# A change to a kernel

A Trainium2 kernel in Tile for eight cores. Each change is traced through the code before it is run; then its result is given, and at the end why.

## The inputs

From the reference program:

~~~python
kernel_name = 'mk_recurrent_d1_jaxref_r4_c8fdad'
~~~

The reference program's inputs, by name, type and shape, before any split over the cores:

~~~text
L0_attn_x: bfloat16 [4, 1024, 256]
L0_attn_w_qkv: bfloat16 [768, 256]
L0_attn_w_out: bfloat16 [256, 256]
L0_ffn_wqkv: bfloat16 [2, 256, 1536]
L0_ffn_q_scale: bfloat16 [2, 64]
L0_ffn_k_scale: bfloat16 [2, 64]
L0_ffn_wo: bfloat16 [2, 512, 256]
L0_ffn_ln_g: bfloat16 [2, 256]
L0_ffn_ln_b: bfloat16 [2, 256]
L0_ffn_w1: bfloat16 [2, 256, 1364]
L0_ffn_b1: bfloat16 [2, 1364]
L0_ffn_w2: bfloat16 [2, 682, 256]
L0_ffn_b2: bfloat16 [2, 256]
~~~

## The kernel

This version passes the check below.

~~~python
import numpy as np
import ml_dtypes
from concourse import mybir
import concourse.bass as bass
from contextlib import ExitStack
BF = mybir.dt.bfloat16
F32 = mybir.dt.float32
H16 = mybir.dt.float16
A = mybir.AluOpType
F = mybir.ActivationFunctionType
HID = 682
NEG = -1e20
CH = [(0, 128), (128, 128), (256, 128), (384, 128), (512, 128), (640, 42)]
def input_shard_spec():
    return {"L0_attn_x": (("core_a", "core_b"), None, None)}
def _pack(c, dt):
    off, o, parts = {}, 0, []
    for k, v in c.items():
        off[k] = (o, v.shape[1])
        parts.append(v)
        o += v.shape[1]
    return np.concatenate(parts, 1).astype(dt), off
def _consts():
    p = np.arange(128)
    col = np.arange(128)
    c = {"ident": np.eye(128)}
    perm = np.zeros((128, 256))
    for sw in range(2):
        for hh in range(2):
            for cc in range(4):
                for s in range(2):
                    for f in range(8):
                        perm[hh * 64 + cc * 16 + s * 8 + f, sw * 128 + hh * 64 + (s ^ sw) * 32 + cc * 8 + f] = 1.0
    c["perm"] = perm
    c["rep"] = (p[:, None] == col[None, :] % 32) * 1.0
    for qk in range(2):
        for hg in range(2):
            c[f"ssq{qk}{hg}"] = (col[None, :] // 8 == 8 * qk + 4 * hg + p[:, None] // 32) * 1.0
            c[f"bc{qk}{hg}"] = (p[:, None] == 8 * (8 * qk + 4 * hg + col[None, :] // 32)) * 1.0
    early = c
    c = {}
    for k in range(4):
        g = np.zeros((128, 135))
        b = np.zeros((128, 128))
        w = np.zeros((128, 128))
        for cc in range(4):
            g[32 * cc + 16, 8 * (4 * k + cc) + 7] = 1.0
            b[8 * (4 * k + cc):8 * (4 * k + cc) + 8, 32 * cc:32 * cc + 16] = 1.0
            hl = (cc % 2) * 4 + 2 * (k % 2) + cc // 2
            for d in range(16):
                w[hl * 16 + d, 32 * cc + d] = 1.0
        c[f"gden{k}"] = g
        c[f"gbc{k}"] = b
        if k < 2:
            c[f"wpad{k}"] = w
    for kd in range(2):
        m = np.full((128, 256), -1.0 / 256)
        m[p, kd * 128 + p] += 1.0
        c[f"cen{kd}"] = m
    c["oct"] = (p[:, None] % 8 == np.arange(256)[None, :] // 32) * 1.0
    c["ones256"] = np.full((128, 128), 1.0 / 256)
    late = c
    t = np.arange(-128, 512)
    f = p % 32
    inv = 1.0 / 10000.0 ** (2.0 * f / 64)
    ang = t[None, :] * inv[:, None]
    base = (2.0 * f + 0.4 * 64) / (1.4 * 64)
    sc = base[:, None] ** ((t[None, :] - 192) / 64.0)
    tl = {"lqc": (8.0 * np.cos(ang) * sc)[:, 128:], "lqs": (8.0 * np.sin(ang) * sc)[:, 128:],
          "lkc": np.cos(ang) / sc, "lks": np.sin(ang) / sc}
    f8 = p % 8
    inv8 = 1.0 / 10000.0 ** (f8 / 8.0)
    sg = np.where((p // 32) % 2 == 1, 1.0, -1.0)
    def tab(t):
        ang = t[None, :] * inv8[:, None]
        return [np.cos(ang), sg[:, None] * np.sin(ang)]
    gtab, sm = [], []
    for h in range(2):
        gtab.append(np.concatenate(tab(np.arange(512)) + tab(np.arange(-512, 0) if h else np.arange(512, 1024)), 1))
        gm = (((p % 32) // 8)[:, None] == np.arange(4)[None, :]) * 1.0
        one = lambda v: np.full((128, 1), v)
        sm.append(np.concatenate([one(float(h)), gm, one(1e-5), one(-30.0), one(15 * np.log(2.0)), one(-15.0),
                                  one(15 * np.log(2.0) + np.log(16.0)), one(0.0), np.zeros((128, 5))], 1))
    bf = ml_dtypes.bfloat16
    j, i = p[:, None], col[None, :]
    prev, own = np.where(i <= j, 0.0, NEG), np.where(i >= j, 0.0, NEG)
    none = np.full((128, 128), NEG)
    safe = {"mask": np.concatenate([prev, own, prev, own], 1), "maskq": np.concatenate([prev.T, own.T], 1)}
    sh = [np.concatenate([prev if h else none, own, prev, own, prev.T if h else none, own.T], 1) for h in range(2)]
    return (_pack(safe, bf), np.concatenate(sh, 0).astype(bf), _pack(early, bf), _pack(late, bf), _pack(tl, np.float16), np.concatenate(gtab, 0).astype(np.float16),
            np.concatenate(sm, 0).astype(np.float32))
def kernel(tc, ins, outs):
    nc = tc.nc
    class Ordered:
        def __init__(self, eng):
            self.eng = eng
        def __getattr__(self, name):
            f = getattr(self.eng, name)
            def call(*a, **k):
                r = f(*a, **k)
                tc.keep_in_program_order(r)
                return r
            return call
    V, S, G, T = Ordered(nc.vector), Ordered(nc.scalar), Ordered(nc.gpsimd), Ordered(nc.tensor)
    (safe_c, soff), safe_h, (early, eoff), (late, loff), (tl, toff), gtab, sm = _consts()
    safe_d = nc.inline_tensor(safe_c, name="csafe")
    safeh_d = nc.inline_tensor(safe_h, name="csafeh")
    early_d = nc.inline_tensor(early, name="cearly")
    late_d = nc.inline_tensor(late, name="clate")
    tl_d = nc.inline_tensor(tl, name="ctab")
    gt_d = nc.inline_tensor(gtab, name="cgtab")
    sm_d = nc.inline_tensor(sm, name="csmall")
    x = ins["L0_attn_x"][0]
    out = outs[0].rearrange("b l d -> (b l) d")
    groups = [list(range(8))]
    pid = nc.partition_id()
    half = pid % 2
    vpid = nc.vector.partition_id()
    slot = (vpid // 2) * 2
    def run(safe, flag):
        es = ExitStack()
        sb = es.enter_context(tc.sbuf_pool(name="sb", bufs=1))
        wk = es.enter_context(tc.sbuf_pool(name="wk", bufs=2)); w0 = es.enter_context(tc.sbuf_pool(name="w0", bufs=1))
        pp = es.enter_context(tc.sbuf_pool(name="pp", bufs=4))
        p4 = es.enter_context(tc.sbuf_pool(name="p4", bufs=4))
        gk = es.enter_context(tc.sbuf_pool(name="gk", bufs=1 if safe else 2))
        pS = es.enter_context(tc.psum_pool(name="pS", bufs=2))
        pA = es.enter_context(tc.psum_pool(name="pA", bufs=1))
        pM = es.enter_context(tc.psum_pool(name="pM", bufs=3))
        def mm(name="mm", shape=(128, 512), dt=F32):
            return pM.tile(list(shape), dt, name=name, tag="mm")
        S.preload_act_table_set("natural_log_exp_and_others")
        es.enter_context(nc.allow_non_contiguous_dma("tiny parameter vectors"))
        ld = nc.sync.dma_start
        xt = sb.tile([128, 8, 256], BF, name="xt")
        ld(out=xt[:, 4:8, :], in_=x[bass.ds(half * 512, 512), :].rearrange("(a p) d -> p a d", p=128))
        ld(out=xt[:, 0:4, :], in_=x[bass.ds(512 - half * 512, 512), :].rearrange("(a p) d -> p a d", p=128))
        sm_t = sb.tile([128, 16], F32, name="smt")
        ld(out=sm_t[:], in_=sm_d[bass.ds(half * 128, 128), :])
        ce = sb.tile([128, early.shape[1]], BF, name="ce")
        ld(out=ce[:], in_=early_d[:, :])
        wqkv, wvl, wo, w1, w2 = [], [], [], [], []
        def load_qkv(l):
            t = p4.tile([128, 2, 1024], BF, name=f"wqkr{l}", tag="k4")
            ld(out=t[:], in_=ins["L0_ffn_wqkv"][l].rearrange("(k p) e -> p k e", p=128)[:, :, 0:1024])
            wqkv.append(t)
            t = sb.tile([128, 2, 512], BF, name=f"wv{l}")
            ld(out=t[:], in_=ins["L0_ffn_wqkv"][l].rearrange("(k p) e -> p k e", p=128)[:, :, 1024:1536])
            wvl.append(t)
        def load_ffn(l):
            t = sb.tile([128, 4, 256], BF, name=f"wo{l}")
            ld(out=t[:], in_=ins["L0_ffn_wo"][l].rearrange("(k p) e -> p k e", p=128))
            wo.append(t)
            t = sb.tile([128, 2, 2 * HID], BF, name=f"w1{l}")
            ld(out=t[:], in_=ins["L0_ffn_w1"][l].rearrange("(k p) e -> p k e", p=128))
            w1.append(t)
            t = sb.tile([128, 6, 256], BF, name=f"w2{l}")
            ld(out=t[:, 0:5, :], in_=ins["L0_ffn_w2"][l][0:640].rearrange("(k p) e -> p k e", p=128))
            ld(out=t[0:42, 5, :], in_=ins["L0_ffn_w2"][l][640:682])
            w2.append(t)
        load_qkv(0)
        qs32 = sb.tile([32, 2, 2, 2], BF, name="qs32")
        ld(out=qs32[:, 0], in_=ins["L0_ffn_q_scale"].rearrange("l (s f) -> f l s", f=32))
        ld(out=qs32[:, 1], in_=ins["L0_ffn_k_scale"].rearrange("l (s f) -> f l s", f=32))
        ct = sb.tile([128, tl.shape[1]], H16, name="ct")
        ld(out=ct[:], in_=tl_d[:, :])
        wg = ins["L0_attn_w_qkv"]
        wst = p4.tile([128, 6, 256], BF, name="wst", tag="k4")
        ld(out=wst[:], in_=wg.rearrange("(a p) d -> p a d", p=128))
        gt_t = sb.tile([128, 2048], H16, name="gtt", tag="gs")
        ld(out=gt_t[:], in_=gt_d[bass.ds(half * 128, 128), :])
        cl_t = sb.tile([128, late.shape[1]], BF, name="clt")
        ld(out=cl_t[:], in_=late_d[:, :])
        load_ffn(0)
        lgb = sb.tile([128, 2, 2, 2], BF, name="lgb")
        ld(out=lgb[:, 0], in_=ins["L0_ffn_ln_g"].rearrange("l (k p) -> p l k", p=128))
        ld(out=lgb[:, 1], in_=ins["L0_ffn_ln_b"].rearrange("l (k p) -> p l k", p=128))
        b1t = sb.tile([128, 4, 6], BF, name="b1t")
        b1v = ins["L0_ffn_b1"].rearrange("l (a h) -> (l a) h", a=2)
        for a in range(4):
            ld(out=b1t[:, a, 0:5], in_=b1v[a, 0:640].rearrange("(k p) -> p k", p=128))
        ld(out=b1t[0:42, :, 5], in_=b1v[:, 640:682].rearrange("a p -> p a"))
        b2t = sb.tile([128, 2, 2], BF, name="b2t")
        ld(out=b2t[:], in_=ins["L0_ffn_b2"].rearrange("l (k p) -> p l k", p=128))
        load_qkv(1)
        load_ffn(1)
        wos = sb.tile([128, 2, 256], BF, name="wos")
        ld(out=wos[:], in_=ins["L0_attn_w_out"].rearrange("(a p) d -> p a d", p=128))
        b2r = sb.tile([1, 256], BF, name="b2r")
        ld(out=b2r[:], in_=ins["L0_ffn_b2"][1:2, :])
        hflag = sm_t[:, 0:1]
        czero = sm_t[:, 10:11]
        eps, cg, cln, cl, clk = (sm_t[:, k:k + 1] for k in (5, 6, 7, 8, 9))
        if safe:
            sc_t = sb.tile([128, safe_c.shape[1]], BF, name="sct")
            ld(out=sc_t[:], in_=safe_d[:, :])
            sh_t = sb.tile([128, 768], BF, name="sht")
            ld(out=sh_t[:], in_=safeh_d[bass.ds(half * 128, 128), :])
        def C(n):
            for tt, of in ((ce, eoff), (cl_t, loff), (ct, toff)) + (((sc_t, soff),) if safe else ()):
                if n in of:
                    o, w = of[n]
                    return tt[:, o:o + w]
        ident = C("ident")
        wqkp = []
        def permute_qk(l, engs):
            t = sb.tile([128, 2, 2, 4, 128], BF, name=f"wqkp{l}", tag="wqkp")
            for qk in range(2):
                for kd in range(2):
                    for s in range(2):
                        engs[qk].tensor_copy(t[:, kd, qk].rearrange("p (hg s) (c f) -> p s hg c f", s=2, f=32)[:, s],
                                             wqkv[l][:, kd, qk * 512:qk * 512 + 512].rearrange("p (hg c s f) -> p s hg c f", c=4, s=2, f=32)[:, s])
            wqkp.append(t)
        def warm(n):
            t = mm("warm")
            for _ in range(n):
                T.matmul(t[:], ident, ce[:, 0:512], start=True, stop=True)
        def ecopy(eng, out_, in_):
            if eng is S:
                S.activation(out_, in_, F.Copy)
            else:
                eng.tensor_copy(out_, in_)
        st = sb.tile([128, 8, 6], F32, name="st")
        mv = sb.tile([128, 8, 2], F32, name="mv")
        rs = sb.tile([128, 8], F32, name="rs")
        xn = p4.tile([128, 8, 256], H16, name="xn", tag="k4")
        xnT = sb.tile([128, 2, 1024], H16, name="xnT", tag="xg")
        identh = sb.tile([128, 128], H16, name="identh")
        vt = sb.tile([128, 5, 8, 66], H16, name="vt")
        gV = sb.tile([128, 8, 16, 32], H16, name="gV")
        G.memset(vt[:, 1:5, :, 64:66], 1.0)
        G.tensor_copy(vt[:, 0, :, 64:66], hflag.unsqueeze(1).to_broadcast([128, 8, 2]))
        XF0 = sb.tile([128, 2, 642], H16, name="XF0", tag="XF")
        def norm_stats(hb):
            for a in range(4 * hb, 4 * hb + 4):
                V.bn_stats(st[:, a, :], xt[:, a, :])
                V.bn_aggr(mv[:, a, :], st[:, a, :])
            sl = slice(4 * hb, 4 * hb + 4)
            S.activation(rs[:, sl], mv[:, sl, 1], F.Ln, bias=eps)
            S.activation(rs[:, sl], rs[:, sl], F.Exp, scale=-0.5)
        def norm_apply(hb):
            for a in range(4 * hb, 4 * hb + 4):
                V.tensor_scalar(out=xn[:, a, :], in0=xt[:, a, :], scalar1=mv[:, a, 0:1], scalar2=rs[:, a:a + 1],
                                op0=A.subtract, op1=A.mult)
        def norm_turn(hb):
            for kd in range(2):
                pt = mm("xtp", (128, 512), H16)
                for a in range(4):
                    T.transpose(pt[:, a * 128:a * 128 + 128], xn[:, 4 * hb + a, kd * 128:kd * 128 + 128], identh[:])
                if hb:
                    V.tensor_copy(XF0[:, kd, 129:641], pt[:])
                else:
                    V.tensor_scalar(out=XF0[:, kd, 0:129], in0=pt[:, 383:512], scalar1=hflag, scalar2=None, op0=A.mult)
                S.activation(xnT[:, kd, 512 * hb:512 * hb + 512], pt[:], F.Copy)
        warm(10)
        V.tensor_copy(identh[:], ident)
        norm_stats(1)
        norm_apply(1)
        permute_qk(0, (G, V))
        norm_turn(1)
        norm_stats(0)
        rp = mm("repp", (128, 8))
        T.matmul(rp[:], C("rep")[0:32], qs32[:].rearrange("p a b c -> p (a b c)"), start=True, stop=True)
        qskf = sb.tile([128, 2, 2, 2], F32, name="qskf")
        V.tensor_copy(qskf[:].rearrange("p a b c -> p (a b c)"), rp[:])
        qskn = sb.tile([128, 2, 2, 2], F32, name="qskn")
        V.tensor_scalar(out=qskn[:], in0=qskf[:], scalar1=-1.0, scalar2=None, op0=A.mult)
        tabs_l = {}
        def prep(l, qk):
            cn, sn, w_ = (("lqc", "lqs", 512), ("lkc", "lks", 640))[qk]
            tb = sb.tile([128, 4, w_], H16, name=f"tab{l}{qk}", tag=f"tab{qk}")
            s1, s2, n2 = qskf[:, qk, l, 0:1], qskf[:, qk, l, 1:2], qskn[:, qk, l, 1:2]
            for k, (src, sc) in enumerate(((cn, s1), (cn, s2), (sn, s1), (sn, n2))):
                V.tensor_scalar(out=tb[:, k, :], in0=C(src), scalar1=sc, scalar2=None, op0=A.mult)
            tabs_l[l, qk] = tb
        lgf = sb.tile([128, 2, 2, 2], F32, name="lgf")
        b2f = sb.tile([128, 2, 2], F32, name="b2f")
        b1f = sb.tile([128, 4, 6], F32, name="b1f")
        def small():
            G.tensor_copy(lgf[:], lgb[:])
            G.tensor_copy(b2f[:], b2t[:])
            G.tensor_copy(b1f[:, :, 0:5], b1t[:, :, 0:5])
            G.tensor_copy(b1f[0:42, :, 5:6], b1t[0:42, :, 5:6])
        def exchange(src, n, name):
            ev = p4.tile([128, 8, n], H16, name=f"ev{name}", tag="k4") if n > 64 else sb.tile([128, 8, n], H16, name=f"ev{name}")
            with tc.collective(replica_groups=groups, shared_outs=[ev[:]], sems=1) as cc:
                (recv,) = cc.sems
                cc.remote_dma_broadcast_einops(ev[:], src, remote_sem=recv, repeat="R p f -> S p R f")
                cc.wait_inc(recv, 16, acquire=[ev[:]])
            return ev
        gQ = sb.tile([128, 2, 4, 512], H16, name="gQ")
        gK = sb.tile([128, 2, 1024], H16, name="gK")
        wqT = sb.tile([128, 2, 2, 2, 2, 128], BF, name="wqT")
        wvT = sb.tile([128, 2, 256], BF, name="wvT")
        def gproj(th, ch, qk):
            tabs = [gt_t[:, (2 * (1 - th) + k) * 512:(2 * (1 - th) + k) * 512 + 512] for k in range(2)]
            eng = G if qk and not ch and not th else V
            ts = []
            for sw in range(2):
                p = mm("gp2")
                for kd in range(2):
                    T.matmul(p[:], wqT[:, kd, qk, ch, sw, :], xnT[:, kd, 512 * th:512 * th + 512], start=(kd == 0), stop=(kd == 1))
                r = gk.tile([128, 512], H16, name=f"gr{sw}")
                ecopy(S, r[:], p[:])
                t = gk.tile([128, 512], H16, name=f"gt{sw}")
                eng.tensor_tensor(out=t[:], in0=r[:], in1=tabs[sw], op=A.mult)
                ts.append(t)
            if qk:
                eng.tensor_tensor(out=gK[:, ch, 512 * th:512 * th + 512], in0=ts[0][:], in1=ts[1][:], op=A.add)
            else:
                t = gk.tile([128, 512], H16, name="gq", tag="gr0")
                V.tensor_tensor(out=t[:], in0=ts[0][:], in1=ts[1][:], op=A.add)
                def masks(cs, eng):
                    for c in cs:
                        eng.tensor_scalar(out=gQ[:, ch, c, :], in0=t[:], scalar1=sm_t[:, 1 + c:2 + c], scalar2=None, op0=A.mult)
                masks((0, 1) if ch == 0 else range(4), G)
                return lambda: masks((2, 3), V)
        def gval(a):
            p = mm("gv")
            for b in range(2):
                for kd in range(2):
                    T.matmul(p[:, b * 256:b * 256 + 256], xnT[:, kd, (a + b) * 128:(a + b) * 128 + 128], wvT[:, kd, :], start=(kd == 0), stop=(kd == 1))
            ecopy(S, gV[:, a:a + 2, :, 0:16], p[:].rearrange("p (b h d) -> p b h d", b=2, d=16))
        def wq_prep(kd):
            for qk in (1, 0):
                pt = mm("wqp")
                for ch in range(2):
                    T.matmul(pt[:, ch * 256:ch * 256 + 256], wst[:, 2 * qk + ch, kd * 128:kd * 128 + 128], C("perm"), start=True, stop=True)
                ecopy(S, wqT[:, kd, qk].rearrange("p a b c -> p (a b c)"), pt[:])
            pt = mm("wvp", (128, 256), BF)
            for a in range(2):
                T.transpose(pt[:, a * 128:a * 128 + 128], wst[:, 4 + a, kd * 128:kd * 128 + 128], ident)
            ecopy(S, wvT[:, kd, :], pt[:])
        late_w = sb.tile([128, 1536], BF, name="late_w")
        woN = late_w[:, 0:512].rearrange("p (a b) -> p a b", a=2)
        woT = late_w[:, 512:1536].rearrange("p (a b) -> p a b", a=4)
        gOn = sb.tile([128, 4, 512], H16, name="gOn")
        dens = sb.tile([128, 128], F32, name="dens")
        def wo_turn():
            pt = mm("woT", (128, 2, 256), BF)
            for ch in range(2):
                for a in range(2):
                    T.transpose(pt[:, ch, a * 128:a * 128 + 128], wos[:, a, ch * 128:ch * 128 + 128], ident)
            V.tensor_copy(woN, pt[:])
        def wo_spread():
            for ch in range(2):
                pt = mm("woP")
                for g in range(2):
                    T.matmul(pt[:, g * 256:g * 256 + 256], C(f"wpad{g}"), woN[:, ch, :], start=True, stop=True)
                V.tensor_copy(woT[:, 2 * ch:2 * ch + 2, :].rearrange("p a b -> p (a b)"), pt[:])
        if safe:
            nident = sb.tile([128, 16], BF, name="nident")
            V.tensor_scalar(out=nident[:], in0=ident[:, 0:16], scalar1=-1.0, scalar2=None, op0=A.mult)
        def transpose_max(mx, n):
            mT = (sb if n == 16 else w0).tile([128, 512], BF, name=f"mT{n}")
            V.memset(mT[:], 0.0)
            p = mm("mTp", (n, 512), BF)
            for b in range(4):
                T.transpose(p[:, b * 128:b * 128 + 128], mx[:, b, :], ident)
            V.tensor_copy(mT[0:n], p[:])
            return mT
        def pick(h):
            return nident[:, h:h + 1].to_broadcast([128, 128])
        def global_max():
            bg(len(pieces))
            mx = w0.tile([128, 4, 16], BF, name="gmx")
            for ch in range(2):
                for hh in range(2):
                    rows = slice(64 * hh, 64 * hh + 64)
                    for c in range(4):
                        for b in range(4):
                            p = pS.tile([128, 2, 512], F32, name="gmp", tag="S")
                            for k in range(2):
                                T.matmul(p[:, k, :], gQ[rows, ch, c, b * 128:b * 128 + 128], gK[rows, ch, 512 * k:512 * k + 512], start=True, stop=True)
                            h = ch * 8 + hh * 4 + c
                            V.tensor_reduce(out=mx[:, b, h:h + 1], in_=p[:].rearrange("p a b -> p (a b)"), op=A.max, axis=mybir.AxisListType.X)
            return transpose_max(mx, 16)
        def gstream():
            units = [(qh, g, m) for qh in range(2) for g in range(4) for m in (4, 5, 6, 7, 0, 1, 2, 3)]
            avs, done, posts = {}, [], []
            def post_a(qh, g, gO):
                dn = mm("gdn", (128, 32))
                for j in range(8):
                    T.matmul(dn[:], C(f"gden{g}")[:, 7 - j:135 - j], gO[:, 32 * j:32 * j + 32], start=(j == 0), stop=(j == 7))
                r = slice(32 * g, 32 * g + 32)
                rd = dens[r, 32 * qh:32 * qh + 32]
                V.reciprocal(rd, dn[r])
                grb = gk.tile([128, 8, 32], BF, name="grb")
                V.tensor_tensor(out=grb[r], in0=C("oct").rearrange("p (j t) -> p j t", j=8)[r], in1=rd.unsqueeze(1).to_broadcast([32, 8, 32]), op=A.mult)
                posts.append(lambda: post_b(qh, g, gO, grb))
            def post_b(qh, g, gO, grb):
                r = slice(32 * g, 32 * g + 32)
                bp = mm("gbp", (128, 256))
                T.matmul(bp[:], C(f"gbc{g}")[r], grb[r].rearrange("p j t -> p (j t)"), start=True, stop=True, tile_position=(32 * g, 0))
                V.tensor_tensor(out=gOn[:, g, 256 * qh:256 * qh + 256], in0=gO[:], in1=bp[:], op=A.mult)
            def finish(k):
                for _ in range(k):
                    (qh, g, m), P = done.pop(0)
                    if m == 4:
                        avs[qh, g] = pA.tile([128, 256], F32, name="gav", tag="gav")
                    av = avs[qh, g]
                    for pos in range(4):
                        cc, hh = pos // 2, pos % 2
                        head = (g // 2) * 8 + hh * 4 + 2 * (g % 2) + cc
                        T.matmul(av[32 * pos:32 * pos + 32, :], gV[:, m, head, :], P[:, hh, cc, :], start=(m == 4), stop=(m == 3), tile_position=(0, 32 * pos))
                    if m == 3:
                        gO = gk.tile([128, 256], BF, name="gO")
                        V.tensor_copy(gO[:], av[:])
                        posts.append(lambda qh=qh, g=g, gO=gO: post_a(qh, g, gO))
            gmT = global_max() if safe else None
            for n, (qh, g, m) in enumerate(units):
                ch = g // 2
                sps = pS.tile([128, 2, 2, 256], F32, name="gSp", tag="S")
                for cc in range(2):
                    for hh in range(2):
                        rows = slice(64 * hh, 64 * hh + 64)
                        T.matmul(sps[:, hh, cc, :], gK[rows, ch, m * 128:m * 128 + 128], gQ[rows, ch, 2 * (g % 2) + cc, 256 * qh:256 * qh + 256], start=True, stop=not safe)
                        if safe:
                            T.matmul(sps[:, hh, cc, :], pick(ch * 8 + hh * 4 + 2 * (g % 2) + cc), gmT[:, 256 * qh:256 * qh + 256], start=False, stop=True)
                P = pp.tile([128, 2, 2, 256], BF, name="gP", tag="gP")
                S.activation(P[:], sps[:], F.Exp, scale=0.25, bias=czero if safe else cg)
                done.append(((qh, g, m), P))
                if n % 2:
                    if posts:
                        posts.pop(0)()
                    if n > 1:
                        finish(2)
                yield len(units) - 1 - n
            finish(2)
            yield -1
            while posts:
                posts.pop(0)()
        stream = gstream()
        def fill(n):
            for _ in range(n):
                next(stream, None)
        def layer(l, XF, halo, plan):
            def wcol(qk, hg, s):
                return lambda kd: wqkp[l][:, kd, qk, 2 * hg + s, :]
            e1 = S if l == 0 else V
            qr = w0.tile([128, 4, 512], H16, name="qr", tag="tA")
            kr = w0.tile([128, 4, 640], H16, name="kr", tag="tB")
            q2 = w0.tile([128, 4, 512], BF, name="q2", tag="tC")
            k2 = w0.tile([128, 4, 640], BF, name="k2", tag="tE")
            def proj(qk):
                for ci in range(4):
                    p = mm("qp")
                    w = wcol(qk, ci // 2, ci % 2)
                    T.matmul(p[:], w(0), XF[:, 0, 129:641], start=True, stop=False)
                    T.matmul(p[:, 1:512], w(1), XF[:, 1, 129:640], start=False, stop=True)
                    if qk:
                        ecopy(V if ci == 2 else S, kr[:, ci, 128:640], p[:])
                        (G if ci < 1 else V).tensor_tensor(out=k2[:, ci, 128:640], in0=kr[:, ci, 128:640], in1=kr[:, ci, 128:640], op=A.mult)
                    else:
                        ecopy(V if ci == 2 else S, qr[:, ci, :], p[:])
                        V.tensor_tensor(out=q2[:, ci, :], in0=qr[:, ci, :], in1=qr[:, ci, :], op=A.mult)
            def vproj(b, eng):
                p = mm("vp")
                for kd in range(2):
                    T.matmul(p[:], XF[:, kd, 1 - kd + 128 * b:129 - kd + 128 * b], wvl[l][:, kd, :], start=(kd == 0), stop=(kd == 1))
                ecopy(eng, vt[:, b, :, 0:64], p[:].rearrange("p (h d) -> p h d", d=64))
            proj(1)
            bg(plan.get("bg0", 0))
            if l == 0:
                prep(0, 1)
            fill(plan.get("proj", 0))
            halo(XF)
            ph = mm("khp")
            pc = mm("c0p", (128, 8))
            for ci in range(4):
                w = wcol(1, ci // 2, ci % 2)
                for kd in range(2):
                    T.matmul(ph[:, ci * 128:ci * 128 + 128], w(kd), XF[:, kd, 1 - kd:129 - kd], start=(kd == 0), stop=(kd == 1))
            for n in range(8):
                w = wcol(n // 4, n % 4 // 2, n % 2)
                for kd in range(2):
                    T.matmul(pc[:, n:n + 1], w(kd), XF[:, kd, 129 - kd:130 - kd], start=(kd == 0), stop=(kd == 1))
            ecopy(S, kr[:, :, 0:128], ph[:].rearrange("p (c t) -> p c t", c=4))
            cz = w0.tile([128, 8], F32, name="c0")
            V.tensor_copy(cz[:], pc[:])
            V.tensor_copy(kr[:, :, 128], cz[:, 4:8])
            V.tensor_tensor(out=k2[:, :, 0:129], in0=kr[:, :, 0:129], in1=kr[:, :, 0:129], op=A.mult)
            proj(0)
            V.tensor_copy(qr[:, :, 0], cz[:, 0:4])
            V.tensor_tensor(out=q2[:, :, 0], in0=qr[:, :, 0], in1=qr[:, :, 0], op=A.mult)
            if l == 0:
                prep(0, 0)
            sq = w0.tile([128, 640], F32, name="sq", tag="f3")
            rq = w0.tile([128, 640], BF, name="rq")
            fill(plan.get("proj0", 0))
            sp = mm("ssqp")
            for n, (qk, ci) in enumerate([(1, c) for c in range(4)] + [(0, c) for c in range(4)]):
                T.matmul(sp[:], C(f"ssq{qk}{ci // 2}"), k2[:, ci, 128:640] if qk else q2[:, ci, :], start=(n == 0), stop=(n == 7))
            V.tensor_scalar(out=sq[:, 128:640], in0=sp[:], scalar1=1e-24, scalar2=None, op0=A.max)
            sp2 = mm("ssqh", (128, 128))
            for ci in range(4):
                T.matmul(sp2[:], C(f"ssq1{ci // 2}"), k2[:, ci, 0:128], start=(ci == 0), stop=(ci == 3))
            V.tensor_scalar(out=sq[:, 0:128], in0=sp2[:], scalar1=1e-24, scalar2=None, op0=A.max)
            fill(plan.get("proj1", 0))
            if l:
                for b in (2, 3, 4):
                    vproj(b, V)
            S.activation(sq[:], sq[:], F.Ln, scale=2.0 ** 30)
            S.activation(rq[:], sq[:], F.Exp, scale=-0.5, bias=cln)
            if l == 0:
                rest = gproj(1, 0, 0)
            Q = w0.tile([128, 4, 512], H16, name="Q", tag="tQ")
            K = w0.tile([128, 4, 640], H16, name="K", tag="tK")
            def spread(hg):
                bs = wk.tile([128, 1152], BF, name="bs")
                for n, (c0, c1, d0, c) in enumerate(((128, 640, 128, f"bc1{hg}"), (0, 128, 0, f"bc1{hg}"), (128, 640, 640, f"bc0{hg}"))):
                    bk = mm("rkb", (128, c1 - c0))
                    T.matmul(bk[:], C(c), rq[:, c0:c1], start=True, stop=True)
                    ecopy(S, bs[:, d0:d0 + c1 - c0], bk[:])
                return bs
            def rope(hg, bs):
                kn = w0.tile([128, 2, 640], H16, name="kn")
                qn = w0.tile([128, 2, 512], H16, name="qn")
                two = lambda ap, w: ap.unsqueeze(1).to_broadcast([128, 2, w])
                V.tensor_tensor(out=kn[:], in0=kr[:, 2 * hg:2 * hg + 2, :], in1=two(bs[:, 0:640], 640), op=A.mult)
                t1 = w0.tile([128, 2, 640], H16, name="t3")
                t2 = w0.tile([128, 2, 640], H16, name="t4")
                V.tensor_tensor(out=t1[:], in0=kn[:], in1=tabs_l[l, 1][:, 0:2, :], op=A.mult)
                V.tensor_tensor(out=t2[:], in0=kn[:], in1=tabs_l[l, 1][:, 2:4, :], op=A.mult)
                for s in range(2):
                    (V if hg else G).tensor_tensor(out=K[:, 2 * hg + s, :], in0=t1[:, s, :], in1=t2[:, 1 - s, :], op=A.add)
                V.tensor_tensor(out=qn[:], in0=qr[:, 2 * hg:2 * hg + 2, :], in1=two(bs[:, 640:1152], 512), op=A.mult)
                t1 = w0.tile([128, 2, 512], H16, name="t5")
                t2 = w0.tile([128, 2, 512], H16, name="t6")
                V.tensor_tensor(out=t1[:], in0=qn[:], in1=tabs_l[l, 0][:, 0:2, :], op=A.mult)
                V.tensor_tensor(out=t2[:], in0=qn[:], in1=tabs_l[l, 0][:, 2:4, :], op=A.mult)
                for s in range(2):
                    V.tensor_tensor(out=Q[:, 2 * hg + s, :], in0=t1[:, s, :], in1=t2[:, 1 - s, :], op=A.add)
            On = w0.tile([128, 4, 512], H16, name="On", tag="tC")
            rdl = dens[:, 64 + 32 * l:96 + 32 * l].rearrange("p (s n) -> p s n", n=4)
            ots = {}
            def local_max(hg):
                mx = w0.tile([128, 4, 4], BF, name="lmx")
                for c in range(4):
                    rows = slice(32 * c, 32 * c + 32)
                    for b in range(4):
                        p = mm("lmp", (128, 256))
                        T.matmul(p[:], ident, sh_t[:, 512:768] if b == 0 else C("maskq"), start=True, stop=False)
                        for s in range(2):
                            T.matmul(p[:], Q[rows, 2 * hg + s, b * 128:b * 128 + 128], K[rows, 2 * hg + s, b * 128:b * 128 + 256], start=False, stop=(s == 1))
                        V.tensor_reduce(out=mx[:, b, c:c + 1], in_=p[:], op=A.max, axis=mybir.AxisListType.X)
                return transpose_max(mx, 4)
            lm = {}
            def scores(hg, qh):
                sps = [pS.tile([128, 2, 4, 128], F32, name="Sp", tag="S") for _ in range(2)]
                if safe:
                    lm[hg] = local_max(hg)
                    for c in range(4):
                        T.matmul(sps[c // 2][:, c % 2].rearrange("p a b -> p (a b)"), ident, sh_t[:, 0:512] if qh == 0 else C("mask"), start=True, stop=False)
                for kb, o, n, c0 in ((2 * qh, 0, 1, 0), (2 * qh + 1, 1, 2, 0), (2 * qh + 2, 3, 1, 1)):
                    for s in range(2):
                        for c in range(4):
                            rows = slice(32 * c, 32 * c + 32)
                            q0 = 256 * qh + 128 * c0
                            T.matmul(sps[c // 2][:, c % 2, o:o + n, :], K[rows, 2 * hg + s, kb * 128:kb * 128 + 128],
                                     Q[rows, 2 * hg + s, q0:q0 + 128 * n], start=(s == 0 and not safe), stop=(s == 1 and not safe))
                if safe:
                    for c in range(4):
                        pk = pick(c)
                        for o, b in ((0, 0), (1, 0), (2, 1), (3, 1)):
                            T.matmul(sps[c // 2][:, c % 2, o, :], pk, lm[hg][:, (2 * qh + b) * 128:(2 * qh + b) * 128 + 128], start=False, stop=(o == 3))
                Ps = []
                for sp in sps:
                    P = pp.tile([128, 2, 4, 128], BF, name="P", tag="P")
                    S.activation(P[:], sp[:], F.Exp, bias=czero if safe else cl)
                    Pv = P[:].rearrange("p e (a o) i -> p e a o i", o=2)
                    for o, sg in ((0, -1), (1, 1)):
                        G.affine_select(out=Pv[:, :, :, o, :], in_=Pv[:, :, :, o, :], pattern=[[0, 2], [0, 2], [sg, 128]], base=0,
                                        channel_multiplier=-sg, compare_op=A.is_ge, fill=0.0)
                    Ps.append(P)
                return Ps
            def values(pr, qh, P):
                ot = mm("ot", (128, 2, 2, 65))
                for e in range(2):
                    h = 2 * pr + e
                    for qb in range(2):
                        for i in range(2):
                            T.matmul(ot[:, qb, e, :], P[:, e, 2 * qb + i, :], vt[:, 2 * qh + qb + i, h, 0:65], start=(i == 0), stop=(i == 1))
                rd = rdl[:, 2 * pr + qh, :].rearrange("p (a b) -> p a b", a=2)
                V.reciprocal(rd, ot[:, :, :, 64])
                on = wk.tile([128, 2, 2, 64], H16, name="on")
                V.tensor_tensor(out=on[:], in0=ot[:, :, :, 0:64], in1=rd.unsqueeze(3).to_broadcast([128, 2, 2, 64]), op=A.mult)
                return on
            def turn(hg, qh, ons):
                for k, on in enumerate(ons):
                    oT = mm("oT", (128, 256), H16)
                    for qb in range(2):
                        T.transpose(oT[:, qb * 128:qb * 128 + 128], on[:, qb].rearrange("p a b -> p (a b)"), identh[:])
                    V.tensor_copy(On[:, 2 * hg + k, 256 * qh:256 * qh + 256], oT[:])
            XA = w0.tile([128, 2, 514], H16, name="XA")
            hcn = w0.tile([128, 2, 2, 512], H16, name="hcn", tag="tE")
            hc, hn = hcn[:, 0], hcn[:, 1]
            def out_half(qh):
                c0 = 256 * qh
                p = mm("wop", (128, 2, 256))
                for o in range(2):
                    for pr in range(4):
                        T.matmul(p[:, o, :], wo[l][:, pr, o * 128:o * 128 + 128], On[:, pr, c0:c0 + 256], start=(pr == 0), stop=(pr == 3))
                V.tensor_tensor(out=XA[:, :, 1 + c0:257 + c0], in0=p[:], in1=XF[:, :, 129 + c0:385 + c0], op=A.add)
            def ln_a(qh):
                c0, c1 = ((0, 257), (257, 512))[qh]
                n = c1 - c0
                hv = hc[:, :, c0:c1]
                for o in range(2):
                    p = mm("cp", (128, n))
                    for kd in range(2):
                        T.matmul(p[:], C(f"cen{kd}")[:, o * 128:o * 128 + 128], XA[:, kd, 1 - kd + c0:1 - kd + c1], start=(kd == 0), stop=(kd == 1))
                    ecopy((V, S)[o], hv[:, o, :], p[:])
                h2 = wk.tile([128, 2, n], BF, name="h2", tag="t1")
                V.tensor_tensor(out=h2[:], in0=hv, in1=hv, op=A.mult)
                return c0, c1, n, hv, h2
            def ln_b(c0, c1, n, hv, h2):
                p = mm("varp", (128, n))
                for o in range(2):
                    T.matmul(p[:], C("ones256"), h2[:, o, :], start=(o == 0), stop=(o == 1))
                lv = wk.tile([128, n], F32, name="lv", tag="t2")
                rst = wk.tile([128, n], H16, name="rst", tag="rst")
                S.activation(lv[:], p[:], F.Ln, bias=eps)
                S.activation(rst[:], lv[:], F.Exp, scale=-0.5)
                nv = hn[:, :, c0:c1]
                V.tensor_tensor(out=nv, in0=hv, in1=rst[:].unsqueeze(1).to_broadcast([128, 2, n]), op=A.mult)
                for o in range(2):
                    V.tensor_scalar(out=nv[:, o, :], in0=nv[:, o, :], scalar1=lgf[:, 0, l, o:o + 1], scalar2=lgf[:, 1, l, o:o + 1],
                                    op0=A.mult, op1=A.add)
            bss = [spread(0)]
            rope(0, bss[0])
            if l == 0:
                rest()
            bss.append(spread(1))
            fill(plan.get("norm", 0))
            bg(plan.get("bg1", 0))
            for b in ((1, 0) if l else (4, 3)):
                vproj(b, S)
            fill(plan.get("rope", 0))
            steps = [(0, 1), (1, 1), (0, 0), (1, 0)]
            Ps = {0: scores(*steps[0])}
            rope(1, bss[1])
            if l == 0:
                fill(2)
                for b in (2, 1, 0):
                    vproj(b, S)
                bg(2)
                fill(2)
                bg(1)
            fill(plan.get("att0", 0))
            ons = {}
            for i in range(1, 5):
                if i < 4:
                    Ps[i] = scores(*steps[i])
                if i >= 2:
                    turn(*steps[i - 2], ons.pop(i - 2))
                hg, qh = steps[i - 1]
                ons[i - 1] = [values(2 * hg + k, qh, P) for k, P in enumerate(Ps.pop(i - 1))]
                if l == 0 and i in (1, 2):
                    prep(1, 2 - i)
                if l == 1 and i < 3:
                    (wo_turn, wo_spread)[i - 1]()
                if i == 3:
                    out_half(1)
                    ev = exchange(XA[:, 1, 505:513], 8, f"a{l}")
                    if l == 0:
                        bg(1)
                        small()
                if i < 4:
                    fill(plan.get("att", 0))
                if i == 1:
                    bg(plan.get("bg3", 0))
            fill(plan.get("att4", 0))
            la = ln_a(1)
            turn(*steps[3], ons.pop(3))
            fill(plan.get("ln0", 0))
            if l == 0:
                permute_qk(1, (G, G))
            out_half(0)
            ln_b(*la)
            fill(plan.get("ln1", 0))
            V.tensor_scalar(out=XA[:, 1, 0:1], in0=ev[:, bass.ds(slot, 1), 7], scalar1=hflag, scalar2=None, op0=A.mult)
            la = ln_a(0)
            fill(plan.get("ln", 0))
            ln_b(*la)
            S.preload_act_table_set("gelu_and_others")
            warm(6)
            ht = w0.tile([128, 6, 512], BF, name="ht", tag="tB")
            gl = w0.tile([128, 6, 512], BF, name="gl", tag="tK")
            def gate(c2):
                pg = pS.tile([128, 2, 512], F32, name="pg", tag="S")
                for ci in (2 * c2, 2 * c2 + 1):
                    c0, cw = CH[ci]
                    for kd in range(2):
                        T.matmul(pg[0:cw, ci % 2, :], w1[l][:, kd, HID + c0:HID + c0 + cw], hn[:, kd, :], start=(kd == 0), stop=(kd == 1))
                for ci in (2 * c2, 2 * c2 + 1):
                    cw = CH[ci][1]
                    S.activation(gl[0:cw, ci, :], pg[0:cw, ci % 2, :], F.Gelu, bias=b1f[0:cw, 2 * l + 1, ci:ci + 1])
            def up(ci):
                c0, cw = CH[ci]
                pa = mm("ap")
                for kd in range(2):
                    T.matmul(pa[0:cw], w1[l][:, kd, c0:c0 + cw], hn[:, kd, :], start=(kd == 0), stop=(kd == 1))
                V.scalar_tensor_tensor(out=ht[0:cw, ci, :], in0=pa[0:cw], scalar=b1f[0:cw, 2 * l, ci:ci + 1], in1=gl[0:cw, ci, :],
                                       op0=A.add, op1=A.mult)
            gate(0)
            gate(1)
            up(0)
            gate(2)
            up(1)
            S.preload_act_table_set("natural_log_exp_and_others")
            if l == 0:
                bg(len(pieces))
            for ci in range(2, 6):
                up(ci)
                if ci < 4:
                    fill(plan.get("ffn", 0))
            fill(2 * plan.get("ffn", 0))
            if l == 1:
                return XA, ht
            XN = sb.tile([128, 2, 642], H16, name="XF1", tag="XF")
            for o in range(2):
                p = mm("w2p")
                for ci, (c0, cw) in enumerate(CH):
                    T.matmul(p[:], w2[l][0:cw, ci, o * 128:o * 128 + 128], ht[0:cw, ci, :], start=(ci == 0), stop=(ci == 5))
                V.scalar_tensor_tensor(out=XN[:, o, 129:641], in0=p[:], scalar=b2f[:, l, o:o + 1], in1=XA[:, o, 1:513], op0=A.add, op1=A.add)
            fill(plan.get("w2", 0))
            xs = sb.tile([128, 2, 129], H16, name="xs")
            V.tensor_copy(xs[:], XN[:, :, 512:641])
            ev = exchange(xs[:].rearrange("p a b -> p (a b)"), 258, "x")
            def halo_x(XN):
                V.tensor_scalar(out=XN[:, :, 0:129], in0=ev[:, bass.ds(slot, 1), :].rearrange("p o (a b) -> p (o a) b", a=2), scalar1=hflag, scalar2=None, op0=A.mult)
            return XN, halo_x
        pieces = [lambda: wq_prep(0), lambda: wq_prep(1), lambda: gproj(1, 0, 1), lambda: (gval(4), gval(6)),
                  lambda: gproj(0, 0, 1), lambda: (gval(0), gval(2)), lambda: gproj(1, 1, 1), lambda: gproj(1, 1, 0), lambda: gproj(0, 1, 1)]
        def bg(n):
            for piece in [pieces.pop(0) for _ in range(min(n, len(pieces)))]:
                piece()
        def halo_0(XF):
            norm_apply(0)
            norm_turn(0)
            G.memset(gV[:], 1.0)
        X1, halo_x = layer(0, XF0, halo_0, {"bg0": 2, "bg1": 1, "att": 2, "bg3": 1, "att4": 2, "ln0": 2, "ln1": 1, "ln": 2, "ffn": 1, "w2": 3})
        XA, ht = layer(1, X1, halo_x, {"proj": 2, "proj0": 2, "proj1": 1, "norm": 1, "rope": 1, "att0": 3, "att": 2, "att4": 2, "ln0": 1, "ln1": 1, "ln": 2, "ffn": 1})
        ones1 = sb.tile([1, 128], BF, name="ones1")
        G.memset(ones1[:], 1.0)
        if not safe:
            okt = sb.tile([128, 128], F32, name="okt")
            okc = sb.tile([128, 1], F32, name="okc")
            okb = sb.tile([128, 8], BF, name="okb")
            okh = sb.tile([128, 8], H16, name="okh")
            evf = sb.tile([128, 8, 8], H16, name="evf")
        fin = sb.tile([128, 4, 256], BF, name="fin", tag="XF")
        fS = sb.tile([128, 4, 256], F32, name="fS", tag="gs")
        ex = p4.tile([128, 4, 256], F32, name="ex", tag="k4")
        evs = [p4.tile([128, 8, 256], BF, name=f"every{t}", tag="k4") for t in range(3)]
        evs.append(sb.tile([128, 8, 256], BF, name="every3", tag="xg"))
        ov = out.rearrange("(r t p) d -> t p r d", r=8, t=4)
        def silu(t):
            h, e, u = fS[:, t:t + 2, :], ex[:, 0:2, :], ex[:, 2:4, :]
            V.tensor_scalar(out=u, in0=h, scalar1=0.0, scalar2=None, op0=A.min)
            V.tensor_scalar(out=h, in0=h, scalar1=0.0, scalar2=None, op0=A.max)
            V.tensor_tensor(out=e, in0=u, in1=h, op=A.subtract)
            yield
            S.activation(e, e, F.Exp)
            V.tensor_tensor(out=u, in0=u, in1=e, op=A.mult)
            V.tensor_tensor(out=h, in0=h, in1=u, op=A.add)
            yield
            S.activation(u, e, F.Ln, bias=1.0)
            S.activation(e, u, F.Exp, scale=-1.0)
            V.tensor_tensor(out=h, in0=h, in1=e, op=A.mult)
            yield
        gates = (k for t in (0, 2) for k in silu(t))
        for t in range(4):
            p = mm("fp", (128, 256))
            for ci, (c0, cw) in enumerate(CH):
                T.matmul(p[:], ht[0:cw, ci, t * 128:t * 128 + 128], w2[1][0:cw, ci, :], start=(ci == 0), stop=False)
            T.matmul(p[:], ones1[:], b2r[:], start=False, stop=False)
            for o in range(2):
                T.matmul(p[:, o * 128:o * 128 + 128], XA[:, o, 1 + t * 128:129 + t * 128], identh[:], start=False, stop=(o == 1))
            V.tensor_copy(fS[:, t, :], p[:])
            if t:
                next(gates)
            fill(2)
        sps = {}
        def out_part(t, gs):
            for g in gs:
                if g == 0:
                    sps[t] = mm("sp", (128, 256))
                T.matmul(sps[t][:], gOn[:, g, t * 128:t * 128 + 128], woT[:, g, :], start=(g == 0), stop=(g == 3))
        def gate_part(t):
            pr_ = wk.tile([128, 256], F32, name="pr_", tag="t2")
            V.tensor_tensor(out=pr_[:], in0=sps[t][:], in1=fS[:, t, :], op=A.mult)
            V.tensor_tensor(out=fin[:, t, :], in0=pr_[:], in1=xt[:, 4 + t, :], op=A.add)
        def final(qh, more):
            check = not safe and not more
            shared = [evs[t][:] for t in (2 * qh, 2 * qh + 1)] + ([evf[:]] if check else [])
            with tc.collective(replica_groups=groups, shared_outs=shared, sems=len(shared)) as cc:
                for k in range(2):
                    t = 2 * qh + k
                    out_part(t, range(4) if more else (3,))
                    gate_part(t)
                    cc.remote_dma_broadcast_einops(evs[t][:], fin[:, t, :], remote_sem=cc.sems[k], repeat="R p f -> S p R f")
                if check:
                    V.tensor_scalar(out=okt[:], in0=dens[:], scalar1=1e-30, scalar2=None, op0=A.is_ge)
                    V.scalar_tensor_tensor(out=okt[:], in0=dens[:], scalar=1e20, in1=okt[:], op0=A.is_le, op1=A.mult)
                    V.tensor_reduce(out=okc[:], in_=okt[:], op=A.min, axis=mybir.AxisListType.X)
                    V.tensor_copy(okb[:], okc[:].to_broadcast([128, 8]))
                    p = mm("okp", (128, 8))
                    T.matmul(p[:], C("ones256"), okb[:], start=True, stop=True)
                    V.tensor_copy(okh[:], p[:])
                    cc.remote_dma_broadcast_einops(evf[:], okh[:], remote_sem=cc.sems[2], repeat="R p f -> S p R f")
                if more:
                    while True:
                        left = next(stream)
                        next(gates, None)
                        if left == 0:
                            for t in (2, 3):
                                out_part(t, range(3))
                        if left < 0:
                            break
                    for _ in stream:
                        pass
                if check:
                    cc.wait_inc(cc.sems[2], 16, acquire=[evf[:]])
                for k in range(2):
                    cc.wait_inc(cc.sems[k], 16, acquire=[evs[2 * qh + k][:]])
            if check:
                sums = sb.tile([1, 1], F32, name="sums")
                V.tensor_reduce(out=sums[:], in_=evf[0:1, :, 0], op=A.add, axis=mybir.AxisListType.X)
                V.tensor_scalar(out=flag[:], in0=sums[:], scalar1=256.0, scalar2=None, op0=A.mult)
            for t in (2 * qh, 2 * qh + 1):
                nc.sync.dma_start(out=ov[t], in_=evs[t][:])
        final(0, True)
        final(1, False)
        es.close()
    with tc.sbuf_pool(name="keep", bufs=1) as keep:
        flag = keep.tile([1, 1], mybir.dt.int32, name="flag")
        run(False, flag)
        good = nc.values_load(flag[:], min_val=0, max_val=1024)
        with tc.If(good < 1024):
            run(True, None)
~~~

## The check

Each version is built for the chip and then run in the instruction-level simulator with its race detector on. The run must end, and the outputs must be finite and agree with the reference within bounds. A version can fail by a data race, a semaphore race, a deadlock, NaN or inf, wrong values, a read of memory that it has not written, or a refusal by the build. The simulator fills memory that was never written with NaN and refuses most reads of bytes that still belong to an earlier tile. Tile gives a tile its slot at its first write; tiles of one tag take their slots in the order in which the code first writes them, while other ready work may be reordered; a deadlock over slots is found when the kernel is built. The race detector takes semaphore waits and drains, with what follows from them, as order. Queue order serves between TensorE's matmuls and transposes, except in the row-tile case below; on another engine it does not order a compute instruction's write after an earlier compute instruction's read, whatever the distance. It also counts as data races, when nothing orders them, two engines on one PSUM bank and 32-partition quadrant, reads included; two matmuls from different row tiles of one tiling mode into one bank and quadrant; and two Pool instructions in which different Q7 cores both read or both write the same 16 partitions, the cores being counted from each operand's start partition. A wait on an engine's compute instruction covers its earlier compute instructions. Most reads of SBUF or PSUM bytes last written under another tensor's name are refused, padding included.

## Change 1, to the kernel above

~~~diff
--- before.py
+++ after.py
@@ -313,8 +313,9 @@
                 def masks(cs, eng):
                     for c in cs:
                         eng.tensor_scalar(out=gQ[:, ch, c, :], in0=t[:], scalar1=sm_t[:, 1 + c:2 + c], scalar2=None, op0=A.mult)
-                masks((0, 1) if ch == 0 else range(4), G)
-                return lambda: masks((2, 3), V)
+                if ch:
+                    masks(range(4), G)
+                return lambda cs: masks(cs, V)
         def gval(a):
             p = mm("gv")
             for b in range(2):
@@ -630,7 +631,7 @@
             bss = [spread(0)]
             rope(0, bss[0])
             if l == 0:
-                rest()
+                rest((0, 1))
             bss.append(spread(1))
             fill(plan.get("norm", 0))
             bg(plan.get("bg1", 0))
@@ -639,14 +640,13 @@
             fill(plan.get("rope", 0))
             steps = [(0, 1), (1, 1), (0, 0), (1, 0)]
             Ps = {0: scores(*steps[0])}
+            if l == 0:
+                fill(2)
+                vproj(2, S)
             rope(1, bss[1])
             if l == 0:
-                fill(2)
-                for b in (2, 1, 0):
-                    vproj(b, S)
+                rest((2, 3))
                 bg(2)
-                fill(2)
-                bg(1)
             fill(plan.get("att0", 0))
             ons = {}
             for i in range(1, 5):
@@ -668,8 +668,9 @@
                         small()
                 if i < 4:
                     fill(plan.get("att", 0))
-                if i == 1:
-                    bg(plan.get("bg3", 0))
+                if l == 0 and i < 3:
+                    bg(1)
+                    vproj(2 - i, S)
             fill(plan.get("att4", 0))
             la = ln_a(1)
             turn(*steps[3], ons.pop(3))
@@ -740,7 +741,7 @@
             norm_apply(0)
             norm_turn(0)
             G.memset(gV[:], 1.0)
-        X1, halo_x = layer(0, XF0, halo_0, {"bg0": 2, "bg1": 1, "att": 2, "bg3": 1, "att4": 2, "ln0": 2, "ln1": 1, "ln": 2, "ffn": 1, "w2": 3})
+        X1, halo_x = layer(0, XF0, halo_0, {"bg0": 2, "bg1": 1, "att0": 1, "att": 2, "bg3": 1, "att4": 2, "ln0": 2, "ln1": 1, "ln": 2, "ffn": 1, "w2": 3})
         XA, ht = layer(1, X1, halo_x, {"proj": 2, "proj0": 2, "proj1": 1, "norm": 1, "rope": 1, "att0": 3, "att": 2, "att4": 2, "ln0": 1, "ln1": 1, "ln": 2, "ffn": 1})
         ones1 = sb.tile([1, 128], BF, name="ones1")
         G.memset(ones1[:], 1.0)
~~~

### Trace

1. The hunks, in order.
 - `gproj`: for `ch == 0` the immediate `masks((0, 1), G)` goes. The returned closure now takes `cs` and runs on V. It touches `gQ`, the tile `t` (name "gq", tag "gr0", pool `gk`) and `sm_t`.
 - Layer, after `rope(0, ...)`: `rest()` becomes `rest((0, 1))`.
 - Layer, after the first `scores`: for l = 0, `fill(2)` and `vproj(2, S)` move ahead of `rope(1, bss[1])`. `rest((2, 3))` and `bg(2)` follow it. The second `fill(2)`, one `bg(1)`, and vproj 1 and 0 leave this place.
 - Step loop: for l = 0 and i = 1, 2, `bg(1)` and `vproj(2 - i, S)` replace `bg(plan.get("bg3", 0))`.
 - Plan for layer 0: `"att0": 1` is added.

2. Piece order in layer 0. `bg0` = 2 pops `wq_prep(0)` and `wq_prep(1)`. `bg1` = 1 pops `gproj(1, 0, 1)`. Then `bg(2)` pops `gval(4), gval(6)` and `gproj(0, 0, 1)`. At i = 1 `gval(0), gval(2)` is popped, at i = 2 `gproj(1, 1, 1)`, and at i = 3 `gproj(1, 1, 0)`. `bg(len(pieces))` takes `gproj(0, 1, 1)`. All nine pieces still run in the fast version.

3. Does the attention output in the fast version find `vt` filled? Blocks 4 and 3 come before the scores, and 2 right after. Steps (0,1) and (1,1) read blocks 2, 3, 4 at i = 1 and 2. Step (0,0) at i = 3 reads 0, 1, 2. Block 1 is written at the end of i = 1 and block 0 at the end of i = 2. This closes in program order.

4. Does the fast global stream read filled operands? `fill(2)` runs n = 0, 1, which are (0, 0, 4) and (0, 0, 5): `gK` ch 0 columns 512 on, from `gproj(1, 0, 1)`, and `gQ[:, 0, 0..1]`, from `rest((0, 1))`. Both are earlier. `att0` runs n = 2 (m = 6). At i = 1, n = 3 does `finish(2)` on m = 4, 5, with `gV` from `gval(4)`. n = 4 (m = 0) reads `gK` th 0 from `gproj(0, 0, 1)`, popped by `bg(2)`. n = 7 at i = 3 finishes m = 6, 7 or later blocks, after `gval(0)` at i = 1. n = 8 (g = 1) reads c = 2, 3, written by `rest((2, 3))`. n = 16 (ch 1) comes at the ffn fills, after `bg(len(pieces))`. The fast order holds.

5. Operands of the new mask calls: `eng.tensor_scalar(out=gQ[:, ch, c, :], in0=t[:], scalar1=sm_t[:, 1 + c:2 + c], ...)` now runs on V for c = 0, 1. It is an SBUF source with a [128, 1] scalar, legal on VectorE as the Trainium skill's VectorE page states; c = 2, 3 ran there already.

6. The lifetime of `t`. It comes from `gk.tile([128, 512], H16, name="gq", tag="gr0")`. The `r` tiles are `gk.tile([128, 512], H16, name=f"gr{sw}")`. Does an unnamed tag follow the name? Yes: with one slot `gt0` and `gt1` are alive together in every `gproj`, so the tag must be the name, and `r` for sw = 0 shares tag "gr0" with `t`. The pool is `bufs=1 if safe else 2`.

7. Fast version, 2 slots. `gproj(1, 0, 0)` takes gr0 number 1 (`r`) and number 2 (`t`). `gproj(1, 0, 1)` takes number 3, which needs number 1's slot. That tile's last reader is the V multiply of the earlier call, so it is free. `t` keeps the other slot until `rest((2, 3))`. The next gr0 tile belongs to `gproj(0, 0, 1)` in `bg(2)`, after that call. This closes for the fast version.

8. Safe version, 1 slot. `run(True, None)` under `tc.If(good < 1024)` is built whatever the run later takes. gr0 number 1 (`r`) is read by the V multiply, then released. Number 2 (`t`) is written by V's add of `ts[0]` and `ts[1]`; that is fine. `rest((0, 1))` reads it. Then `bg(plan.get("bg1", 0))` traces `gproj(1, 0, 1)`, whose sw = 0 `ecopy(S, r[:], p[:])` is the first write of number 3.

9. Can number 3 get the slot? The only slot belongs to number 2 until all its accessors finish, and the last of them is `rest((2, 3))`, traced after `rope(1, bss[1])`. In `gproj(1, 0, 1)`, `eng = G if qk and not ch and not th else V` gives V since th = 1. So V's `eng.tensor_tensor(out=t[:], in0=r[:], ...)` on number 3 stands ahead of `rest((2, 3))` in V's order. Could the scheduler lift `rest((2, 3))` past it? `V` is `Ordered`, which calls `tc.keep_in_program_order(r)` on every instruction, so it cannot. The S copy waits for `rest((2, 3))`, `rest((2, 3))` stands behind the V multiply, and the V multiply waits for the S copy: a cycle.

10. Was the cycle absent before? `rest()` carried (2, 3) immediately after `rope(0, ...)`, and the G masks were issued inside `gproj`. All readers of `t` therefore preceded `gproj(1, 0, 1)`, and one slot was enough. The diff moved the last reader beyond it.

11. A second place in the safe version: the first `fill(2)` starts `gstream`, whose `global_max()` calls `bg(len(pieces))` and then reads `gQ[rows, ch, c, ...]` for every c. Now c = 2, 3 of ch 0 are written only later, by `rest((2, 3))`, so those matmuls would read parts of this `gQ` that nothing has written yet. This needs the safe branch to execute, whereas the cycle in step 9 is met while the kernel is built.

12. Weighing. The fast version's order holds at every place tried. The safe version has a slot cycle on tag "gr0" with one buffer, certain on every schedule because V is kept in program order, and the build finds it. The unwritten `gQ` read ranks behind it, since that branch may never run. The forecast is a deadlock reported at build time.

Verdict before the run: it deadlocks (chance of passing: 4 in 100).

### Result

The version deadlocked.

~~~text
concourse.bass_interp.DeadlockException: Deadlock detected!
Tile gr0_3031 (needed by I-3032, InstActivation from kernel.py::100) is waiting for a slot of tag 'gr0' (without tag= or offset=, a tile's tag is its name) of pool 'gk' (bufs=1); all of that tag's slots are held by gq_2983.
Tile vp_3047 (needed by I-3048, InstMatmult from kernel.py::100) is waiting for a slot of tag 'mm' of pool 'pM' (bufs=3); all of that tag's slots are held by gp2_3028, gp2_3035, vp_3043.
If the tiles on a line above must be live at the same time, raise bufs= for their tag or give some of them another tag.
Core 0, ins I-3034, InstTensorTensor from kernel.py::100 deadlocked waiting for instruction I-3032, InstActivation from kernel.py::100 to complete in instruction I-3034
Core 0, ins I-3039, InstActivation from kernel.py::100 deadlocked waiting for instruction I-3032, InstActivation from kernel.py::100 to start in instruction I-3039
Core 0, ins I-3050, InstActivation from kernel.py::1
~~~

## Trying a fix

Steps 8 and 9 found this fault: gq_2983 is the tile t, gr0_3031 the next r, I-3032 its S copy, I-3034 the V multiply; vp_3047 waits behind them. Writing all four masks early when safe also cures step 11, unlike another tag.

~~~diff
--- before.py
+++ after.py
@@ -632,5 +632,5 @@
             rope(0, bss[0])
             if l == 0:
-                rest((0, 1))
+                rest(range(4) if safe else (0, 1))
             bss.append(spread(1))
             fill(plan.get("norm", 0))
@@ -646,5 +646,5 @@
             rope(1, bss[1])
             if l == 0:
-                rest((2, 3))
+                rest(() if safe else (2, 3))
                 bg(2)
             fill(plan.get("att0", 0))
~~~

In the safe version all four readers of t now stand before gproj(1, 0, 1), so the single gr0 slot is released in time, and global_max finds every mask of channel 0 written. The fast version keeps the split and its two slots, and no memory is added. The remaining risk is a second fault in the moved fills: global_max now precedes rope(1), and stream positions shift by one. The slots and operands recounted there close, so a pass is likely. Chance of passing: 86 in 100.

The patched version passed the check.

The pass confirms that the slot cycle on tag "gr0" is gone, so the patch cures the fault for the check; the patched version was not run on a chip. It does not show that the safe arm executed, so the cure of step 11 rests on the code. The safe build gives up the split: V writes all four masks right after `rope(0, bss[0])`. The fast build keeps it.

## Why change 1 failed

The rule, from the code and the message: a slot frees only after the tile's last accessor, so with one buffer nothing that this accessor must follow may need a later tile of the tag; here V's program order put the multiply that needs the later tile ahead of the accessor. Before the change, `rest()` ran whole before `gproj(1, 0, 1)`, which left the single slot of the safe build free in time.

On a chip. The build stops while the instructions are being ordered, so no program exists and nothing reaches a chip.

The trace in hindsight. Steps 8 and 9 decided it, and the message bears them out. It also settles step 6's inference that an unnamed tag is the tile's name.

Step 4 is imprecise in "n = 7 at i = 3 finishes m = 6, 7 or later blocks". n = 5, at i = 2, finishes m = 6, 7; n = 7 finishes m = 0, 1. `gval(0), gval(2)` at i = 1 still comes first, so the conclusion stands.

Step 11's second fault, `global_max` reading `gQ` c = 2, 3 before `rest((2, 3))`, is real in the printed order, but no run showed it.

To carry over. When a tile's last reader is moved later, check every tile of its tag first written in between, with the smallest `bufs` any built variant uses, here the `safe` arm's single slot.
